# A change to a kernel

A Trainium2 kernel in raw Bass. Each change is traced through the code before it is run; then its result is given, and at the end why.

## The inputs

From the reference program:

~~~python
kernel_name = 'mk_gnn_resnorm_d2_gnn_r32_e8f6f0'
~~~

The reference program's inputs, by name, type and shape:

~~~text
x: float32 [512, 256]
src: int32 [16384]
dst: int32 [16384]
edge_attr_512: float32 [16384, 512]
L0_gnn_m0_w: float32 [512, 256]
L0_gnn_m0_b: float32 [256]
L0_gnn_m1_w: float32 [256, 256]
L0_gnn_m1_b: float32 [256]
L0_gnn_m2_w: float32 [256, 256]
L0_gnn_m2_b: float32 [256]
L0_gnn_d0_w: float32 [256, 1024]
L0_gnn_d0_b: float32 [1024]
L0_gnn_d1_w: float32 [1024, 1024]
L0_gnn_d1_b: float32 [1024]
L0_gnn_d2_w: float32 [1024, 256]
L0_gnn_d2_b: float32 [256]
L0_gnn_ln1_g: float32 [256]
L0_gnn_ln1_b: float32 [256]
L0_gnn_ln2_g: float32 [256]
L0_gnn_ln2_b: float32 [256]
L1_gnn_Wq: float32 [256, 256]
L1_gnn_Wk: float32 [256, 256]
L1_gnn_Wv: float32 [256, 256]
L1_gnn_O_w: float32 [256, 256]
L1_gnn_O_b: float32 [256]
L1_gnn_ln1_w: float32 [256]
L1_gnn_ln1_b: float32 [256]
L1_gnn_f1_w: float32 [256, 512]
L1_gnn_f1_b: float32 [512]
L1_gnn_f2_w: float32 [512, 256]
L1_gnn_f2_b: float32 [256]
L1_gnn_ln2_w: float32 [256]
L1_gnn_ln2_b: float32 [256]
L1_gnn_gru_w_ih: float32 [256, 768]
L1_gnn_gru_w_hh: float32 [256, 768]
L1_gnn_gru_b_ih: float32 [768]
L1_gnn_gru_b_hh: float32 [768]
~~~

## The kernel

This version passes the check below. Parts that the changes do not touch are left out, as marked.

~~~python
from contextlib import ExitStack
import concourse.bass as bass
from concourse import mybir
F32 = mybir.dt.float32
F32R = mybir.dt.float32r
BF16 = mybir.dt.bfloat16
FP16 = mybir.dt.float16
I32 = mybir.dt.int32
ALU = mybir.AluOpType
ACT = mybir.ActivationFunctionType
AX_X = mybir.AxisListType.X
P = 128
N = 512
H = 256
# ... lines 15 to 17 left out
HEADS = 8
DH = H // HEADS
BLK = 512
TB = BLK // P
NBLK = E // BLK
KE = EIN // P
KH = H // P
KD = D // P
NC = N // P
# ... lines 27 to 29 left out
SORT_BLOCKS = (4,) * 6 + (3,) * 2
SORTS = len(SORT_BLOCKS)
SORT_FIRST = tuple(sum(SORT_BLOCKS[:s]) for s in range(SORTS))
# ... lines 33 to 59 left out
def gnn_kernel(nc, x_rows_d, edges_d, src_d, dst_d, w0_d, w1_d, w2_d, m2b_d, cols_d, rows_d, d0_d, d1_d, d2_d,
               wqk_d, wv_d, wo_d, f1_d, f2_d, wih_d, whh_d, out_d):
    ctx = ExitStack()
    with ctx:
# ... lines 64 to 66 left out
        def sem(name):
            return ctx.enter_context(nc.semaphore(name))
# ... lines 69 to 154 left out
        part, part_late = w_raw[:, 2 * N:3 * N].bitcast(I32), w_hi_free[:, 0:N]
# ... lines 156 to 165 left out
        skip = sb("skip", [P, NC, H])
        xp = sb("xp", [P, NC, H])
        act_T = sb("act_T", [P, KH, N])
        bias_sum = sb("bias_sum", [P, 2, H])
        w_ih = sb("w_ih", [P, KH, 3 * H])
        w_hh = sb("w_hh", [P, KH, 3 * H])
# ... lines 172 to 194 left out
        gate_hi = sb("gate_hi", [P, KH, N], F32R)
        gate_lo = sb("gate_lo", [P, KH, N], F32R)
        gate_act_mem.close()
        mem[0] = second_mem
        qk_rows = sb("qk_rows", [P, NC, 2 * H])
        v_rows = sb("v_rows", [P, NC, H])
        cand = sb("cand", [P, NC, H])
        prod01 = sb("prod01", [P, 2, HEADS * HEADS * DH])
        probs = sb("probs", [P, NC, HEADS, HEADS])
        top = sb("top", [P, NC * HEADS])
        total = sb("total", [P, NC * HEADS])
        x1 = sb("x1", [P, NC, H])
        h_rows = sb("h_rows", [P, NC, H])
# ... lines 208 to 212 left out
        gru_hi = sb("gru_hi", [P, KH, 4 * H], F32R)
        gru_lo = sb("gru_lo", [P, KH, 4 * H], F32R)
        prod = (prod01[:, 0], prod01[:, 1], prod2[:], f1_T[:].rearrange("p k n -> p (k n)"))
        rz = prod01[:, 0].rearrange("p (c n) -> p c n", c=NC)
        one_less_z = prod01[:, 1, 0:NC * H].rearrange("p (c f) -> p c f", c=NC)
        kept = prod01[:, 1, NC * H:].rearrange("p (c f) -> p c f", c=NC)
# ... lines 219 to 226 left out
        SCORE_BANK, OUT_BANK = (2, 6, 2), (3, 1, 0)
        D0_BANK = (0, 1, 6, 7)
        D1_BANK = (4, 5, 2, 3)
        GRU_BANKS = (0, 4, 6, 0)
        NODE_HALF = (range(0, NC // 2), range(NC // 2, NC))
        NH = N // 2
        HALF = (slice(0, NH), slice(NH, N))
# ... lines 234 to 239 left out
        def row(name, lo=0, n=None):
            at, size = ROWS[name]
            return rows[:, at + lo:at + lo + (n or size)]
        def product_rows(c):
            return ps[:, 4 + c, 0:H]
        def sum_rows(c):
# ... lines 246 to 251 stand in the diff
            return bias_sum[:, i]
        def row_all(name):
            return row(name).rearrange("p (a f) -> p a f", a=1).to_broadcast([P, NC, H])
        x_loaded = [sem("x_loaded0"), sem("x_loaded1")]
        x0_loaded = [sem(f"x0_loaded{k}") for k in range(KE)]
        x0_hi_done, x0_lo_done = sem("x0_hi_done"), sem("x0_lo_done")
# ... lines 258 to 282 left out
        hat_ready, hat_turned, act_ready = sem("hat_ready"), sem("hat_turned"), sem("act_ready")
        skip_ready = sem("skip_ready")
        d0_done, d1_done, d2_done = sem("d0_done"), sem("d1_done"), sem("d2_done")
        gelu_out, gelu_split = sem("gelu_out"), sem("gelu_split")
        d1w_hi_done, d1w_split = sem("d1w_hi_done"), sem("d1w_split")
        d2w_hi_done, d2w_split = sem("d2w_hi_done"), sem("d2w_split")
# ... lines 289 to 298 stand in the diff
        gru_loaded, rz_done = sem("gru_loaded"), sem("rz_done")
        gru_done, rz_sig = sem("gru_done"), sem("rz_sig")
        cand_ready, cand_tanh = sem("cand_ready"), sem("cand_tanh")
        out_ready, out_stored = sem("out_ready"), sem("out_stored")
        dve_step = sem("dve_step")
        var_ready, rstd_ready, halves = sem("var_ready"), sem("rstd_ready"), sem("halves")
        W = [slice(g * KH * H, (g + 1) * KH * H) for g in range(4)]
        K_HALF = (slice(0, KE // 2), slice(KE // 2, KE))
# ... lines 307 to 323 left out
        def _(sp):
# ... lines 325 to 327 left out
            def reload(q):
                sort, c, n = CHUNKS[q]
                if c == 0:
                    past = SORT_FIRST[sort] + SORT_BLOCKS[sort]
                    for par in range(2):
                        sp.wait_ge(scattered[par], 64 * ((past + 1 - par) // 2))
# ... lines 334 to 347 left out
            sp.dma_start(m2b[:], m2b_d[:, 0:H].to_broadcast([P, H])).then_inc(m2b_loaded, 16)
# ... lines 349 to 369 left out
            sp.dma_start(rows[:], rows_d.to_broadcast([P, NROWS])).then_inc(rows_loaded, 16)
# ... lines 371 to 381 left out
        def _(pool):
# ... lines 383 to 425 left out
            norms = [0]
            def inverse_std(chunks):
                norms[0] += 1
                cs = slice(chunks[0], chunks[-1] + 1)
                pool.wait_ge(var_ready, norms[0])
                pool.tensor_tensor(rstd[:, cs], var_eps[:, cs], minus_half[:, cs], ALU.pow).then_inc(rstd_ready, 1)
# ... lines 432 to 434 left out
            inverse_std(NODE_HALF[0])
            inverse_std(NODE_HALF[1])
            pool.wait_ge(rows_loaded, 16)
            for i, (norm_bias, bias) in enumerate((("ln1_b", "d2_b"), ("t_ln1_b", "f2_b"))):
                pool.tensor_tensor(bias_sum[:, i], row(norm_bias), row(bias), ALU.add).then_inc(bias_sums, 2)
# ... lines 440 to 450 stand in the diff
            act.dma_start(dst_i[:], dst_d).then_inc(idx_loaded, 16)
            def round_x(b):
                for h in range(2):
                    if h == 0:
                        act.wait_ge(x_loaded[b % 2], 16 * ((b + 1) // 2))
# ... lines 456 to 458 left out
            def gelu(done, out_hi, bank, bias, rest_done, rests, hi_signal, signal, b, m):
                act.wait_ge(done, 2 * b + m + 1)
                nc.scalar.activation(out_hi[:, m], ps[:, bank], ACT.Gelu, bias=col(bias, m)).then_inc(hi_signal, 1)
                wait(act, rest_done, rests)
                nc.scalar.activation(m_out[:, m], ps[:, bank], ACT.Gelu, bias=col(bias, m)).then_inc(signal, 1)
# ... lines 464 to 467 left out
            def gelu_2(b, h):
# ... lines 469 to 471 left out
                two = slice(2 * h, 2 * h + 2)
# ... lines 473 to 499 left out
            def counts_zero(s):
                act.wait_ge(count_out, 2 * s + 2)
                for r in range(2):
                    fields = group_cnt[:, 2 * r:2 * r + 2]
                    nc.scalar.activation(fields, fields, ACT.Copy, scale=0.0).then_inc(count_zero, 1)
# ... lines 505 to 545 left out
            def affine(half, scale, bias):
                turned[0] += 1
                act.wait_ge(hat_turned, turned[0])
                for k in range(KH):
                    out, src = act_T[:, k, HALF[half]], turned_bank(half, k)
                    if scale:
                        nc.scalar.activation(out, src, ACT.Identity, bias=col(bias, k),
                                             scale=col(scale, k)).then_inc(act_ready, 1)
# ... lines 554 to 559 left out
            def gelu_split_out(i, out, bias, hi):
# ... lines 561 to 563 left out
                nc.scalar.activation(hi, out, ACT.Gelu, bias=bias).then_inc(gelu_out, 1)
# ... lines 565 to 567 left out
            for i in range(2 * KD):
# ... lines 569 to 575 left out
                gelu_split_out(i, ps[:, D0_BANK[m % 4], 0:NH], col("d0_b", m), d0_hi[:, m, HALF[half]])
            for m in range(KD):
# ... lines 578 to 581 left out
                if m in (3, 4):
                    act.wait_ge(d2_loaded, 16)
                    ks = slice((m - 3) * 4, (m - 3) * 4 + 4)
                    nc.scalar.activation(d2w_hi[:, ks], d2_w[:, ks], ACT.Copy).then_inc(d2w_hi_done, 1)
            act.wait_ge(bias_sums, 5)
            for out, at in ((b_hi_lo[0:33, 0:3 * H], span("b_ih")), (b_hi_lo[0:33, 3 * H:], (span("b_hh")[0] + 2 * H, span("b_hh")[1]))):
                nc.scalar.activation(out, rows[0:33, slice(*at)], ACT.Copy).then_inc(b_hi_done, 1)
            def qkv(c):
                act.wait_ge(qkv_done, c + 1)
                nc.scalar.activation(qk_rows[:, c], ps[:, c % 2], ACT.Copy).then_inc(qkv_out, 1)
                nc.scalar.activation(v_rows[:, c], ps[:, 4 + c % 2, 0:H], ACT.Copy).then_inc(qkv_out, 1)
            act.wait_ge(qkv_loaded, 32)
            nc.scalar.activation(wqk_turned[:].rearrange("p k (t d h) -> p (k t) d h", t=2, h=HEADS),
                                 wqk[:].rearrange("p k (t h d) -> p (k t) d h", t=2, h=HEADS),
# ... lines 596 to 604 stand in the diff
            affine(0, None, None)
            nc.scalar.activation(top[:, 0:1], cols[:, 0:1], ACT.Exp, scale=0.0)
# ... lines 607 to 624 stand in the diff
            for half in range(2):
                affine(half, "t_ln1_w", "t_ln1_b")
                for pair in range(2):
                    act.wait_ge(f1_done, 2 * half + pair + 1)
                    for m in (2 * pair, 2 * pair + 1):
                        nc.scalar.activation(f1_T[:, m, HALF[half]], ps[:, pair, (m % 2) * NH:(m % 2 + 1) * NH], ACT.Relu,
                                             bias=col("f1_b", m)).then_inc(f1_relu, 1)
            def gate_inputs(half):
                turned[0] += 1
                act.wait_ge(hat_turned, turned[0])
                for out in (gate_hi, act_T):
                    for k in range(KH):
                        nc.scalar.activation(out[:, k, HALF[half]], turned_bank(half, k), ACT.Identity,
                                             bias=col("t_ln2_b", k), scale=col("t_ln2_w", k)).then_inc(gate_act, 1)
            gate_inputs(0)
            for c in range(NC):
                act.wait_ge(rz_done, c + 1)
                nc.scalar.activation(rz[:, c], ps[:, GRU_BANKS[c]], ACT.Sigmoid)
                nc.scalar.activation(one_less_z[:, c], ps[:, GRU_BANKS[c], H:2 * H], ACT.Sigmoid,
                                     scale=-1.0).then_inc(rz_sig, 1)
# ... lines 645 to 649 left out
        def _(dve):
            def rest_x(b, h):
                dve.wait_ge(x_hi_done, 2 * b + h + 1)
                ks = K_HALF[h]
                nc.vector.tensor_tensor(x_lo[:, b % 2, ks], x_raw[:, b % 2, ks], x_hi[:, b % 2, ks].bitcast(F32),
                                        ALU.subtract).then_inc(x_lo_done, 1)
            def rest_w(g):
                dve.wait_ge(w_hi_done, g + 1)
                nc.vector.tensor_tensor(w_lo[:, W[g]], w_raw[:, W[g]], w_hi[:, W[g]].bitcast(F32),
                                        ALU.subtract).then_inc(w_split, 1)
# ... lines 660 to 672 left out
            def group_edges():
                dve.wait_ge(consts, 1)
                idx_wait()
                for size in sorted(set(SORT_BLOCKS), reverse=True):
                    sorts = [s for s in range(SORTS) if SORT_BLOCKS[s] == size]
                    first, past = SORT_FIRST[sorts[0]] * TB, (SORT_FIRST[sorts[-1]] + size) * TB
# ... lines 679 to 712 left out
            def group_tiles():
                one = slice(0, 1)
# ... lines 715 to 734 left out
            def pad_rows():
# ... lines 736 to 754 left out
                nc.vector.tensor_tensor(pad_place[:], pad_row[:], pad_n[:], ALU.add).then_inc(pads_placed, 1)
            def rest(hi, lo, signal, done, b, m):
                dve.wait_ge(signal, 2 * b + m + 1)
                nc.vector.tensor_tensor(lo[:, m], m_out[:, m], hi[:, m].bitcast(F32), ALU.subtract).then_inc(done, 1)
# ... lines 759 to 762 left out
            def biased(b, h):
# ... lines 764 to 766 left out
                nc.vector.tensor_tensor(m2_in[:, h].rearrange("p (t f) -> p t f", t=2),
                                        ps[:, (bank_y(b), 0)[h]].rearrange("p (t f) -> p t f", t=2),
                                        m2b[:].rearrange("p (a f) -> p a f", a=1).to_broadcast(two), ALU.add).then_inc(m2_biased, 1)
# ... lines 770 to 781 left out
            def rest_sorted(q):
                _, _, n = CHUNKS[q]
                dve.wait_ge(sorted_hi_done, q + 1)
                nc.vector.tensor_tensor(sorted_lo[:, q % 2, 0:n], sorted_raw[:, q % 2, 0:n, 0:H],
                                        sorted_hi[:, q % 2, 0:n].bitcast(F32), ALU.subtract).then_inc(sorted_ready, 1)
            def direct_hots(i, t):
# ... lines 788 to 790 left out
                nc.vector.tensor_scalar(direct_pack[:, i, t], iota[:, 0:2 * P], near, unit, ALU.is_equal,
                                        ALU.mult).then_inc(direct_hot_done, 1)
            def rest_direct(b, h):
                i, two = DIRECT.index(b), slice(2 * h, 2 * h + 2)
                dve.wait_ge(gelu2, 2 * b + h + 1)
                nc.vector.tensor_tensor(direct_lo[i][:, two], m2[:, b % 2, two, 0:H], direct_hi[i][:, two].bitcast(F32),
                                        ALU.subtract).then_inc(direct_split, 1)
            def add_counts(s, r, far):
# ... lines 799 to 808 left out
                nc.vector.tensor_tensor(into, into, field.rearrange("p (g n) -> p g n", g=2), ALU.add).then_inc(count_step, 1)
            def rest_x0(k):
# ... lines 811 to 814 left out
                nc.vector.tensor_tensor(x_lo[:, 0, k], x_raw[:, 0, k], x_hi[:, 0, k].bitcast(F32),
                                        ALU.subtract).then_inc(x_lo_done if k % 2 else x0_lo_done, 1)
# ... lines 817 to 894 left out
            def step(ins):
                steps[0] += 1
                ins.then_inc(dve_step, 1)
                return steps[0]
            def link(ins):
                dve.wait_ge(dve_step, step(ins))
            def variance(chunks):
                cs = slice(chunks[0], chunks[-1] + 1)
                for c in chunks:
                    ins = nc.vector.bn_aggr(mean_var[:, c], stats[:, c])
                link(ins)
                nc.vector.tensor_scalar(var_eps[:, cs], mean_var[:, cs, 1], LN_EPS, None, ALU.add).then_inc(var_ready, 1)
                norms[0] += 1
            def moments(chunks):
                variance(chunks)
                dve.wait_ge(rstd_ready, norms[0])
            norms = [0]
            def normed(src, out, c):
                return nc.vector.tensor_scalar(out[:, c], src[:, c], mean_var[:, c, 0:1], rstd[:, c:c + 1],
                                               ALU.subtract, ALU.mult)
            def sums_and_stats(chunks, done, product, add, behind_first=None):
                written = []
                for c in chunks:
                    dve.wait_ge(done, c + 1)
                    written.append(step(nc.vector.tensor_tensor(res[:, c], product(c), add[:, c], ALU.add)))
                    if behind_first and c == chunks[0]:
                        behind_first()
                for c, at in zip(chunks, written):
                    dve.wait_ge(dve_step, at)
                    ins = nc.vector.bn_stats(stats[:, c], res[:, c])
                link(ins)
            def norm(half, done, product, add, behind_first=None):
                sums_and_stats(NODE_HALF[half], done, product, add, behind_first)
                moments(NODE_HALF[half])
                hats_written(half, lambda c: normed(res, hat, c))
            hats = [0]
            def hats_written(half, one):
# ... lines 932 to 944 stand in the diff
                nc.vector.tensor_tensor(d1w_lo[:, m % 2], d1_w[:, :, m * P:(m + 1) * P], d1w_hi[:, m % 2].bitcast(F32),
                                        ALU.subtract).then_inc(d1w_split, 1)
            def rest_gelu(i, n, hi, lo):
                dve.wait_ge(gelu_out, i + 1)
                nc.vector.tensor_tensor(lo, d_T[:, i % 4, 0:n], hi.bitcast(F32), ALU.subtract).then_inc(gelu_split, 1)
            dve.wait_ge(direct_summed, 1)
            dve.wait_ge(early_loaded, 48)
            for half in range(2):
                written = []
                dve.wait_ge(group_summed, 2 * half + 2)
                for c in NODE_HALF[half]:
                    written.append(step(nc.vector.scalar_tensor_tensor(res[:, c], sum_rows(c), 1.0 / 30.0, x_rows[:, c],
                                                                       ALU.mult, ALU.add)))
                for c, at in zip(NODE_HALF[half], written):
                    dve.wait_ge(dve_step, at)
                    last = nc.vector.bn_stats(stats[:, c], res[:, c])
                    if c == NODE_HALF[1][0]:
                        last.then_inc(sums_read, 1)
                link(last)
                moments(NODE_HALF[half])
                hats_written(half, lambda c: normed(res, hat, c))
            for i in range(2 * KD):
                half, m = divmod(i, KD)
                rest_gelu(i, NH, d0_hi[:, m, HALF[half]], d0_lo[:, m, HALF[half]])
# ... lines 969 to 973 left out
            for m in range(KD):
# ... lines 975 to 980 left out
                if m == 5:
# ... lines 982 to 987 left out
                    nc.vector.tensor_tensor(ih, ih, hh, ALU.add).then_inc(bias_sums, 1)
                if m == 6:
                    dve.wait_ge(gru_loaded, 32)
                    ih, hh = (x[:, :, 0:2 * H] for x in (w_ih, w_hh))
                    nc.vector.tensor_tensor(ih, ih, hh, ALU.add).then_inc(rz_weights, 1)
                if m in (3, 4):
                    dve.wait_ge(d2w_hi_done, m - 2)
                    ks = slice((m - 3) * 4, (m - 3) * 4 + 4)
                    nc.vector.tensor_tensor(d2w_lo[:, ks], d2_w[:, ks], d2w_hi[:, ks].bitcast(F32),
                                            ALU.subtract).then_inc(d2w_split, 1)
            link(nc.vector.tensor_scalar(two_ones[0:33], ident[0:33], 0.0, None, ALU.mult))
            for at in (0, 32):
                nc.vector.tensor_scalar(two_ones[at:at + 1], ident[at:at + 1], 0.0, 1.0, ALU.mult, ALU.add).then_inc(b_split, 1)
            dve.wait_ge(b_hi_done, 2)
            lo = b_hi_lo[32:33]
            nc.vector.tensor_tensor(lo[:, 0:3 * H], rows[32:33, slice(*span("b_ih"))], lo[:, 0:3 * H].bitcast(F32),
                                    ALU.subtract).then_inc(b_split, 1)
            nc.vector.tensor_tensor(lo[:, 3 * H:], rows[32:33, span("b_hh")[0] + 2 * H:span("b_hh")[1]],
                                    lo[:, 3 * H:].bitcast(F32), ALU.subtract).then_inc(b_split, 1)
            dve.wait_ge(skip_ready, skips[0])
            def between_norms(chunks):
                marks = [step(nc.vector.scalar_tensor_tensor(res[:, c], res[:, c], mean_var[:, c, 0:1], row("ln2_g"),
                                                             ALU.subtract, ALU.mult)) for c in chunks]
                for i, c in enumerate(chunks):
                    dve.wait_ge(dve_step, marks[i])
                    marks[i] = step(nc.vector.scalar_tensor_tensor(res[:, c], res[:, c], rstd[:, c:c + 1], x_rows[:, c],
                                                                   ALU.mult, ALU.add))
                for i, c in enumerate(chunks):
                    dve.wait_ge(dve_step, marks[i])
                    ins = nc.vector.bn_stats(stats[:, c], res[:, c])
                link(ins)
            sums_and_stats(NODE_HALF[0], d2_done, product_rows, skip)
            moments(NODE_HALF[0])
            between_norms(NODE_HALF[0])
            moments(NODE_HALF[0])
            hats_written(0, lambda c: normed(res, xp, c))
            sums_and_stats(NODE_HALF[1], d2_done, product_rows, skip)
            moments(NODE_HALF[1])
# ... lines 1026 to 1088 stand in the diff
            link(nc.vector.tensor_tensor(view, sm, v, ALU.mult))
            nc.vector.tensor_reduce(x1[:, 3].rearrange("p (h d) -> p h d", h=HEADS), view, AX_X,
                                    ALU.add).then_inc(x1_ready, 1)
            dve.wait_ge(hat_ready, hats[0])
            for half in range(2):
                cs = slice(2 * half, 2 * half + 2)
                link(nc.vector.tensor_tensor(skip[:, cs], xp[:, cs], row_half(row("O_b")), ALU.add))
            dve.wait_ge(x1_ready, 1)
            dve.wait_ge(x1_out, NC - 1)
# ... lines 1098 to 1136 stand in the diff
            def out_written(c):
# ... lines 1138 to 1150 stand in the diff
            def w(n, k, m, part):
                at = ((0, KE, KE + KH)[n] + k) * H
                return part[:, at + m * P:at + (m + 1) * P]
            def passes(a_hi, a_lo, b_hi, b_lo):
                return (a_hi, b_hi), (a_hi, b_lo), (a_lo, b_hi)
            def layer_0(b, m):
# ... lines 1157 to 1294 left out
            hats = [0]
            acts = [0]
            def turn_rows(src, half):
                for i, c in enumerate(NODE_HALF[half]):
                    hats[0] += 1
                    pe.wait_ge(hat_ready, hats[0])
# ... lines 1301 to 1321 left out
            for i in range(2 * KD):
# ... lines 1323 to 1331 left out
                to_columns(d0_w, KH, m, act_T, half, ps[:, D0_BANK[m % 4], 0:NH]).then_inc(d0_done, 1)
# ... lines 1333 to 1346 left out
            for c in range(NC):
                for k in range(KD):
                    if c == 0:
                        pe.wait_ge(gelu_split, 2 * KD + k + 1)
                    e = slice(c * P, (c + 1) * P)
                    ops = passes(d1_hi[:, k, e], d1_lo[:, k, e], d2w_hi[:, k], d2w_lo[:, k])
                    for i, (a, b) in enumerate(ops):
                        last = nc.tensor.matmul(product_rows(c), a, b, start=(k == 0 and i == 0),
# ... lines 1355 to 1357 left out
            turned = [turn_rows(xp, 0), None]
            pe.wait_ge(qkv_loaded, 32)
            pe.wait_ge(wqk_ready, 1)
            def qkv(c):
                pe.wait_ge(act_ready, turned[c // 2])
                if c >= 2:
                    pe.wait_ge(qkv_out, 2 * c - 2)
                if c == NC - 1:
                    pe.wait_ge(wv_ready, 1)
                qk_w, v_w = (wqk, wv_turned) if c == NC - 1 else (wqk_turned, wv)
                for bank, weights, width in ((c % 2, qk_w, 2 * H), (4 + c % 2, v_w, H)):
                    for k in range(KH):
# ... lines 1370 to 1380 stand in the diff
            def gather(s):
                if s < NC - 1:
                    pe.wait_ge(x1_out, s + 1)
                else:
                    pe.wait_ge(x1_ready, 1)
                for c in range(NC):
                    last = nc.tensor.matmul(product_rows(c), count[:, s, c * P:(c + 1) * P], x1[:, s], start=(s == 0),
                                            stop=(s == NC - 1))
                    if s == NC - 1 and c % 2:
# ... lines 1390 to 1409 stand in the diff
                to_rows(act_T, KH, wo, half, o_done)
            turned = [turn_rows(hat, 0), None]
            for half in range(2):
                pe.wait_ge(act_ready, turned[half])
                for pair in range(2):
                    for m in (2 * pair, 2 * pair + 1):
                        last = to_columns(f1_w, KH, m, act_T, half, ps[:, pair, (m % 2) * NH:(m % 2 + 1) * NH])
                    last.then_inc(f1_done, 1)
                for c in NODE_HALF[half]:
# ... lines 1419 to 1422 left out
                    for k in range(4):
                        if c == NODE_HALF[half][0]:
                            pe.wait_ge(f1_relu, 4 * half + k + 1)
                        last = nc.tensor.matmul(product_rows(c), f1_T[:, k, c * P:(c + 1) * P], f2_w[:, k],
                                                start=(k == 0), stop=(k == 3))
                    last.then_inc(f2_done, 1)
            pe.wait_ge(gru_split, 2 * KH)
            pe.wait_ge(b_split, 4)
            def gate_biases(c):
                if GRU_BANKS[c] in GRU_BANKS[:c]:
                    first = GRU_BANKS.index(GRU_BANKS[c])
                    pe.wait_ge(rz_sig, first + 1)
# ... lines 1435 to 1438 left out
            def gates(c):
                bank = GRU_BANKS[c]
                e = slice(c * P, (c + 1) * P)
                pe.wait_ge(gate_act, 4 * (c // 2) + 2)
                for i, at in enumerate((0, 2 * H)):
                    n = slice(at, at + 2 * H)
                    for a, w_part in ((gate_hi, gru_hi), (gate_hi, gru_lo), (gate_lo, gru_hi)):
                        if i == 0 and a is gate_lo:
                            pe.wait_ge(gate_split, c // 2 + 1)
# ... lines 1448 to 1495 left out
~~~

## The check

Each version is built for the chip and then run in the instruction-level simulator with its race detector on. The run must end, and the outputs must be finite and agree with the reference within bounds. A version can fail by a data race, a semaphore race, a deadlock, NaN or inf, wrong values, a read of memory that it has not written, or a refusal by the build. The simulator fills memory that was never written with NaN and refuses most reads of bytes that still belong to an earlier tile.

## Change 1, to the kernel above

~~~diff
--- before.py
+++ after.py
@@ -246,6 +246,19 @@
             return group_sum[:, c]
         def turned_bank(half, k):
             return ps[:, 2 + half, k * NH:(k + 1) * NH]
+        def last_scores(heads):
+            q = qk_rows[:, 3, 0:H].rearrange("p (h a d) -> p h a d", h=HEADS, a=1)
+            k = qk_rows[:, 3, H:2 * H].rearrange("p (a g d) -> p a g d", a=1, g=HEADS)
+            part = [P, heads.stop - heads.start, HEADS, DH]
+            out = prod[3].rearrange("p (h g d) -> p h g d", h=HEADS, g=HEADS)
+            return out[:, heads], q[:, heads].to_broadcast(part), k.to_broadcast(part), ALU.mult
+        LOW_HEADS, HIGH_HEADS = slice(0, HEADS // 2), slice(HEADS // 2, HEADS)
+        def halves_of(c):
+            half = HEADS * H // 2
+            return prod[c][:, 0:half], prod[c][:, 0:half], prod[c][:, half:], ALU.add
+        def gate_rest(half):
+            part = (slice(None), slice(None), HALF[half])
+            return gate_lo[part], act_T[part], gate_hi[part].bitcast(F32), ALU.subtract
         def row_half(r):
             return r.rearrange("p (a f) -> p a f", a=1).to_broadcast([P, NC // 2, H])
         def bias_row(i):
@@ -289,10 +302,12 @@
         qkv_done, qkv_out = sem("qkv_done"), sem("qkv_out")
         scores_ready, exp_done = sem("scores_ready"), sem("exp_done")
         prod_ready, prod_summed = sem("prod_ready"), sem("prod_summed")
+        out_made, out_halved, scores_half = sem("out_made"), sem("out_halved"), sem("scores_half")
         x1_out, x1_ready, gathered = sem("x1_out"), sem("x1_ready"), sem("gathered")
         rz_weights = sem("rz_weights")
         gru_hi_done, gru_split = sem("gru_hi_done"), sem("gru_split")
-        gate_act, gate_split = sem("gate_act"), sem("gate_split")
+        gate_act, gate_split, kept_ready = sem("gate_act"), sem("gate_split"), sem("kept_ready")
+        gru_out_rows, kept_product = sem("gru_out_rows"), sem("kept_product")
         wqk_ready, wv_ready = sem("wqk_ready"), sem("wv_ready")
         bias_sums, b_hi_done, b_split = sem("bias_sums"), sem("b_hi_done"), sem("b_split")
         o_done, f1_done, f1_relu, f2_done = sem("o_done"), sem("f1_done"), sem("f1_relu"), sem("f2_done")
@@ -440,11 +455,35 @@
             for half in range(2):
                 inverse_std(NODE_HALF[half])
                 inverse_std(NODE_HALF[half])
+            pool.wait_ge(out_made, 1)
+            pool.tensor_tensor(*halves_of(0)).then_inc(out_halved, 1)
+            pool.wait_ge(qkv_out, 2 * NC)
+            pool.tensor_tensor(*last_scores(LOW_HEADS)).then_inc(scores_half, 1)
+            pool.wait_ge(out_made, 2)
+            pool.tensor_tensor(*halves_of(1)).then_inc(out_halved, 1)
+            pool.wait_ge(gru_hi_done, 2)
+            for k in range(KH):
+                hi, lo = gru_hi[:, k], gru_lo[:, k]
+                for w_in, at, n in ((w_ih, 0, 3 * H), (w_hh, 3 * H, H)):
+                    pool.tensor_tensor(lo[:, at:at + n], w_in[:, k, 3 * H - n:], hi[:, at:at + n].bitcast(F32),
+                                       ALU.subtract).then_inc(gru_split, 1)
             for _ in ("o", "f2"):
                 for half in range(2):
                     inverse_std(NODE_HALF[half])
+            def keep_part(c):
+                pool.wait_ge(rz_sig, c + 1)
+                pool.wait_ge(gru_out_rows, c // 2 + 1)
+                pool.tensor_tensor(kept[:, c], h_rows[:, c], rz[:, c, H:2 * H], ALU.mult).then_inc(kept_product, 1)
+                pool.wait_ge(kept_product, c + 1)
+                pool.tensor_tensor(kept[:, c], kept[:, c], xp[:, c], ALU.add).then_inc(kept_ready, 1)
             for c in range(NC):
-                inverse_std([c])
+                if c:
+                    inverse_std([c - 1])
+                keep_part(c)
+                if c == 0:
+                    pool.wait_ge(gate_act, 8)
+                    pool.tensor_tensor(*gate_rest(1)).then_inc(gate_split, 1)
+            inverse_std([NC - 1])
         @block.scalar
         def _(act):
             act.dma_start(src_i[:], src_d).then_inc(idx_loaded, 16)
@@ -596,9 +635,9 @@
                                  ACT.Copy).then_inc(wqk_ready, 1)
             nc.scalar.activation(wv_turned[:].rearrange("p k (d g) -> p k d g", g=HEADS),
                                  wv[:].rearrange("p k (g d) -> p k d g", g=HEADS), ACT.Copy).then_inc(wv_ready, 1)
-            def exponential(c, at):
+            def exponential(c, past, at):
                 act.wait_ge(scores_ready, at)
-                nc.scalar.activation(probs[:, c], probs[:, c], ACT.Exp, scale=float(DH) ** -0.5).then_inc(exp_done, 1)
+                nc.scalar.activation(probs[:, c:past], probs[:, c:past], ACT.Exp, scale=float(DH) ** -0.5).then_inc(exp_done, 1)
             def sums_out(c, at):
                 act.wait_ge(prod_summed, at)
                 nc.scalar.activation(x1[:, c], ps[:, OUT_BANK[c], 0:H], ACT.Copy).then_inc(x1_out, 1)
@@ -607,18 +646,17 @@
             qkv(0)
             qkv(1)
             affine(1, None, None)
-            exponential(0, 1)
-            exponential(1, 2)
+            exponential(0, 1, 1)
+            exponential(1, 2, 2)
             qkv(2)
             qkv(3)
-            sums_out(0, 3)
+            sums_out(0, 4)
+            exponential(2, 4, 3)
             act.wait_ge(rz_weights, 1)
             for w_in, at in ((w_ih, 0), (w_hh, 3 * H)):
                 n = 3 * H if at == 0 else H
                 nc.scalar.activation(gru_hi[:, :, at:at + n], w_in[:, :, 3 * H - n:], ACT.Copy).then_inc(gru_hi_done, 1)
-            exponential(2, 3)
             sums_out(1, 5)
-            exponential(3, 4)
             sums_out(2, 6)
             for half in range(2):
                 affine(half, None, None)
@@ -932,13 +970,17 @@
                 for c in NODE_HALF[half]:
                     one(c).then_inc(hat_ready, 1)
                 hats[0] += len(NODE_HALF[half])
-            def rows_after(half, weight, bias, add, hat_count):
+            def rows_after(half, weight, bias, add, hat_count, written=None):
                 dve.wait_ge(hat_ready, hat_count)
                 cs = slice(2 * half, 2 * half + 2)
                 out = skip if add else h_rows
                 link(nc.vector.tensor_tensor(out[:, cs], hat[:, cs], row_half(row(weight)), ALU.mult))
-                nc.vector.tensor_tensor(out[:, cs], out[:, cs], row_half(add if add else row(bias)), ALU.add).then_inc(skip_ready, 1)
-                skips[0] += 1
+                last = nc.vector.tensor_tensor(out[:, cs], out[:, cs], row_half(add if add else row(bias)), ALU.add)
+                if written:
+                    last.then_inc(written, 1)
+                else:
+                    last.then_inc(skip_ready, 1)
+                    skips[0] += 1
             skips = [0]
             def rest_d1w(m):
                 dve.wait_ge(d1w_hi_done, m + 1)
@@ -1026,63 +1068,63 @@
             between_norms(NODE_HALF[1])
             pairs = [P, HEADS, HEADS, DH]
             score_pairs = [P, DH, HEADS, HEADS]
-            def score_products(c):
+            def score_products(c, dims=slice(0, DH)):
                 dve.wait_ge(qkv_out, 2 * c + 1)
-                q = qk_rows[:, c, 0:H].rearrange("p (d h a) -> p d h a", h=HEADS, a=1).to_broadcast(score_pairs)
-                k = qk_rows[:, c, H:2 * H].rearrange("p (d a g) -> p d a g", a=1, g=HEADS).to_broadcast(score_pairs)
+                part = [P, dims.stop - dims.start, HEADS, HEADS]
+                q = qk_rows[:, c, 0:H].rearrange("p (d h a) -> p d h a", h=HEADS, a=1)[:, dims].to_broadcast(part)
+                k = qk_rows[:, c, H:2 * H].rearrange("p (d a g) -> p d a g", a=1, g=HEADS)[:, dims].to_broadcast(part)
                 view = prod[c].rearrange("p (d h g) -> p d h g", h=HEADS, g=HEADS)
-                return nc.vector.tensor_tensor(view, q, k, ALU.mult)
+                nc.vector.tensor_tensor(view[:, dims], q, k, ALU.mult).then_inc(prod_ready, 1)
             def scores(c, at):
                 dve.wait_ge(prod_summed, at)
                 part_sums = ps[:, SCORE_BANK[c], 0:H].rearrange("p (d r) -> p r d", d=4)
                 link(nc.vector.tensor_reduce(probs[:, c].rearrange("p h g -> p (h g)"), part_sums, AX_X, ALU.add))
             def each_g(t, c):
                 return t[:, c * HEADS:(c + 1) * HEADS].rearrange("p (r a) -> p r a", a=1).to_broadcast([P, HEADS, HEADS])
-            def less_top(c):
-                link(nc.vector.tensor_reduce(top[:, c * HEADS:(c + 1) * HEADS], probs[:, c], AX_X, ALU.max))
-                nc.vector.tensor_tensor(probs[:, c], probs[:, c], each_g(top, c), ALU.subtract).then_inc(scores_ready, 1)
-            def softmax(c, at):
+            def of_heads(t, c, past):
+                return t[:, c * HEADS:past * HEADS].rearrange("p (c h) -> p c h", h=HEADS)
+            def each_g(t, c, past):
+                one = t[:, c * HEADS:past * HEADS].rearrange("p (c h a) -> p c h a", h=HEADS, a=1)
+                return one.to_broadcast([P, past - c, HEADS, HEADS])
+            def less_top(c, past):
+                link(nc.vector.tensor_reduce(of_heads(top, c, past), probs[:, c:past], AX_X, ALU.max))
+                nc.vector.tensor_tensor(probs[:, c:past], probs[:, c:past], each_g(top, c, past),
+                                        ALU.subtract).then_inc(scores_ready, 1)
+            def softmax(c, past, at):
                 dve.wait_ge(exp_done, at)
-                one = slice(c * HEADS, (c + 1) * HEADS)
-                link(nc.vector.tensor_reduce(total[:, one], probs[:, c], AX_X, ALU.add))
+                one = slice(c * HEADS, past * HEADS)
+                link(nc.vector.tensor_reduce(of_heads(total, c, past), probs[:, c:past], AX_X, ALU.add))
                 link(nc.vector.reciprocal(total[:, one], total[:, one]))
-                link(nc.vector.tensor_tensor(probs[:, c], probs[:, c], each_g(total, c), ALU.mult))
+                link(nc.vector.tensor_tensor(probs[:, c:past], probs[:, c:past], each_g(total, c, past), ALU.mult))
             def out_products(c):
                 dve.wait_ge(qkv_out, 2 * c + 2)
                 sm = probs[:, c].rearrange("p h (g a) -> p g h a", a=1).to_broadcast(pairs)
                 v = v_rows[:, c].rearrange("p (g a d) -> p g a d", a=1, g=HEADS).to_broadcast(pairs)
                 return nc.vector.tensor_tensor(prod[c].rearrange("p (g h d) -> p g h d", h=HEADS, g=HEADS), sm, v, ALU.mult)
-            def halves_added(c, made):
-                dve.wait_ge(dve_step, made)
-                half = HEADS * H // 2
-                nc.vector.tensor_tensor(prod[c][:, 0:half], prod[c][:, 0:half], prod[c][:, half:],
-                                        ALU.add).then_inc(prod_ready, 1)
             dve.wait_ge(d2_done, NC)
-            moments(NODE_HALF[1])
-            score_products(0).then_inc(prod_ready, 1)
+            variance(NODE_HALF[1])
+            score_products(0, slice(0, DH // 2))
+            dve.wait_ge(rstd_ready, norms[0])
             hats_written(1, lambda c: normed(res, xp, c))
-            score_products(1).then_inc(prod_ready, 1)
+            score_products(0, slice(DH // 2, DH))
+            score_products(1)
             for c in range(2):
                 scores(c, c + 1)
-                less_top(c)
-                softmax(c, c + 1)
+                less_top(c, c + 1)
+                softmax(c, c + 1, c + 1)
                 if c == 0:
-                    out_made = step(out_products(c))
-            halves_added(0, out_made)
-            score_products(2).then_inc(prod_ready, 1)
-            out_products(1).then_inc(prod_ready, 1)
+                    out_products(0).then_inc(out_made, 1)
+            score_products(2)
+            out_products(1).then_inc(out_made, 1)
             dve.wait_ge(qkv_out, 2 * NC)
-            q = qk_rows[:, 3, 0:H].rearrange("p (h a d) -> p h a d", h=HEADS, a=1).to_broadcast(pairs)
-            k = qk_rows[:, 3, H:2 * H].rearrange("p (a g d) -> p a g d", a=1, g=HEADS).to_broadcast(pairs)
-            view = prod[3].rearrange("p (h g d) -> p h g d", h=HEADS, g=HEADS)
-            link(nc.vector.tensor_tensor(view, q, k, ALU.mult))
-            scores(2, 4)
-            less_top(2)
-            softmax(2, 3)
+            made = step(nc.vector.tensor_tensor(*last_scores(HIGH_HEADS)))
+            scores(2, 3)
+            dve.wait_ge(dve_step, made)
+            dve.wait_ge(scores_half, 1)
+            link(nc.vector.tensor_reduce(probs[:, 3], last_scores(slice(0, HEADS))[0], AX_X, ALU.add))
+            less_top(2, 4)
+            softmax(2, 4, 3)
             out_products(2).then_inc(prod_ready, 1)
-            link(nc.vector.tensor_reduce(probs[:, 3], view, AX_X, ALU.add))
-            less_top(3)
-            softmax(3, 4)
             sm = probs[:, 3].rearrange("p h (a g) -> p h a g", a=1).to_broadcast([P, HEADS, DH, HEADS])
             v = v_rows[:, 3].rearrange("p (a d g) -> p a d g", a=1, g=HEADS).to_broadcast([P, HEADS, DH, HEADS])
             view = prod[3].rearrange("p (h d g) -> p h d g", h=HEADS, d=DH)
@@ -1098,39 +1140,26 @@
             for half in range(2):
                 dve.wait_ge(gathered, half + 1)
                 hats_written(half, lambda c: nc.vector.tensor_tensor(hat[:, c], x1[:, c], product_rows(c), ALU.mult))
-            def rest_gru(k):
-                dve.wait_ge(gru_hi_done, 2)
-                hi, lo = gru_hi[:, k], gru_lo[:, k]
-                for w_in, at, n in ((w_ih, 0, 3 * H), (w_hh, 3 * H, H)):
-                    nc.vector.tensor_tensor(lo[:, at:at + n], w_in[:, k, 3 * H - n:], hi[:, at:at + n].bitcast(F32),
-                                            ALU.subtract).then_inc(gru_split, 1)
-            def rest_gate(half):
-                dve.wait_ge(gate_act, 4 * half + 4)
-                part = (slice(None), slice(None), HALF[half])
-                nc.vector.tensor_tensor(gate_lo[part], act_T[part], gate_hi[part].bitcast(F32),
-                                        ALU.subtract).then_inc(gate_split, 1)
-            rest_gru(0)
+            def rest_gate():
+                dve.wait_ge(gate_act, 4)
+                nc.vector.tensor_tensor(*gate_rest(0)).then_inc(gate_split, 1)
             for half in range(2):
                 norm(half, o_done, product_rows, skip)
                 rows_after(half, "t_ln1_w", None, bias_row(1), hats[0])
             for half in range(2):
                 dve.wait_ge(skip_ready, skips[0])
-                norm(half, f2_done, product_rows, skip, (lambda: rest_gru(1)) if half == 0 else (lambda: rest_gate(0)))
-                rows_after(half, "t_ln2_w", "t_ln2_b", None, hats[0])
-            dve.wait_ge(skip_ready, skips[0])
-            def keep_part(c):
-                dve.wait_ge(rz_sig, c + 1)
-                link(nc.vector.tensor_tensor(kept[:, c], h_rows[:, c], rz[:, c, H:2 * H], ALU.mult))
-                return step(nc.vector.tensor_tensor(kept[:, c], kept[:, c], xp[:, c], ALU.add))
+                norm(half, f2_done, product_rows, skip, rest_gate if half else None)
+                rows_after(half, "t_ln2_w", "t_ln2_b", None, hats[0], gru_out_rows)
             def candidate_in(c):
                 dve.wait_ge(gru_done, c + 1)
+                dve.wait_ge(rz_sig, c + 1)
                 bank = GRU_BANKS[c] + 1
                 link(nc.vector.tensor_tensor(cand[:, c], ps[:, bank, H:2 * H], rz[:, c, 0:H], ALU.mult))
                 nc.vector.tensor_tensor(cand[:, c], cand[:, c], ps[:, bank, 0:H], ALU.add).then_inc(cand_ready, 1)
-            def gru_out(c, kept_at):
+            def gru_out(c):
                 dve.wait_ge(cand_tanh, c + 1)
                 link(nc.vector.tensor_tensor(res[:, c], one_less_z[:, c], cand[:, c], ALU.mult))
-                dve.wait_ge(dve_step, kept_at)
+                dve.wait_ge(kept_ready, c + 1)
                 link(nc.vector.tensor_tensor(res[:, c], res[:, c], kept[:, c], ALU.add))
                 link(nc.vector.bn_stats(stats[:, c], res[:, c]))
                 variance([c])
@@ -1138,13 +1167,10 @@
                 dve.wait_ge(rstd_ready, norms[0])
                 normed(res, hat, c).then_inc(out_ready, 1)
             for c in range(NC):
-                kept_at = keep_part(c)
                 candidate_in(c)
-                if c == 0:
-                    rest_gate(1)
                 if c:
                     out_written(c - 1)
-                gru_out(c, kept_at)
+                gru_out(c)
             out_written(NC - 1)
         @block.tensor
         def _(pe):
@@ -1370,11 +1396,10 @@
                         last = nc.tensor.matmul(ps[:, bank, 0:width], act_T[:, k, c * P:(c + 1) * P], weights[:, k],
                                                 start=(k == 0), stop=(k == KH - 1))
                 last.then_inc(qkv_done, 1)
-            sums = [0]
-            def add_up(c, bank, parts=HEADS):
-                sums[0] += 1
-                pe.wait_ge(prod_ready, sums[0])
+            def add_up(c, bank, ready, counts, parts=HEADS):
                 for j in range(parts):
+                    if j * len(counts) % parts == 0:
+                        pe.wait_ge(ready, counts[j * len(counts) // parts])
                     last = nc.tensor.matmul(ps[:, bank, 0:H], ident[:], prod[c][:, j * H:(j + 1) * H],
                                             start=(j == 0), stop=(j == parts - 1))
                 last.then_inc(prod_summed, 1)
@@ -1390,20 +1415,21 @@
                         last.then_inc(gathered, 1)
             qkv(0)
             qkv(1)
-            add_up(0, SCORE_BANK[0])
+            add_up(0, SCORE_BANK[0], prod_ready, (1, 2))
             turned[1] = turn_rows(xp, 1)
-            add_up(1, SCORE_BANK[1])
+            add_up(1, SCORE_BANK[1], prod_ready, (3,))
             qkv(2)
             qkv(3)
-            add_up(0, OUT_BANK[0], HEADS // 2)
-            add_up(2, SCORE_BANK[2])
+            add_up(2, SCORE_BANK[2], prod_ready, (4,))
+            add_up(0, OUT_BANK[0], out_halved, (1,), HEADS // 2)
             pe.wait_ge(qkv_out, 2 * NC)
-            add_up(1, OUT_BANK[1])
+            add_up(1, OUT_BANK[1], out_halved, (2,), HEADS // 2)
             pe.wait_ge(count_step, 1 + 4 * COUNTS)
             gather(0)
-            add_up(2, OUT_BANK[2])
-            for s in range(1, NC):
-                gather(s)
+            gather(1)
+            add_up(2, OUT_BANK[2], prod_ready, (5,))
+            gather(2)
+            gather(3)
             pe.wait_ge(second_loaded, SECOND)
             for half in range(2):
                 pe.wait_ge(act_ready, turn_rows(hat, half))
~~~

### Trace

1. Hunks in order.
- Hunk 1 adds the helpers `last_scores`, `halves_of` and `gate_rest`, over `qk_rows`, `prod`, `gate_lo`, `act_T` and `gate_hi`.
- Hunk 2 adds six semaphores: `out_made`, `out_halved`, `scores_half`, `kept_ready`, `gru_out_rows`, `kept_product`.
- Hunk 3 gives Pool the head-half sums, half of chunk 3's score products, the `gru_lo` split, `gate_lo` half 1 and the `kept` parts.
- Hunks 4 and 5 widen `exponential` to a chunk range and reorder ACT.
- Hunk 6 lets `rows_after` signal `gru_out_rows`.
- Hunk 7 reworks DVE attention: chunk 0's scores in two halves, chunks 2 and 3 in one softmax.
- Hunks 8 and 9 remove `rest_gru` and `keep_part` from DVE and wait on Pool instead.
- Hunks 10 and 11 give `add_up` explicit semaphores and counts and reorder the PE calls.

2. Shapes in `last_scores`. `q` is [P,8,1,32], `q[:, heads]` is [P,4,1,32], broadcast to [P,4,8,32]. `k` [P,1,8,32] broadcasts to the same shape, and `out[:, heads]` matches. Chunk 3 uses the unturned `wqk` on PE (`c == NC - 1`), so the (h d) layout is right. `last_scores(slice(0, HEADS))[0]` is the whole [P,8,8,32] view, reduced to `probs[:, 3]`. Every Pool operand added is SBUF, so the Trainium skill's PSUM page, which bars GpSimd from PSUM, is respected. The subtractions into `gru_lo` and `gate_lo` are fp32 inputs with F32R output, as on DVE before; the Trainium skill does not separate the engines there.

3. `prod_ready` counts. DVE increments: chunk 0 dims 0:16 gives 1, dims 16:32 gives 2, `score_products(1)` 3, `score_products(2)` 4, `out_products(2)` 5. PE asks for (1,2), (3,), (4,), (5,). In `add_up(0, ..., (1, 2))` with 8 parts, `j * 2 % 8 == 0` holds at j=0 and j=4. Dims 0:16 fill 16*64 = 1024 columns, exactly parts 0 to 3. Does DVE need PE between the two halves? It waits only on `rstd_ready` from Pool, whose fourth inverse_std precedes `out_made`. No cycle.

4. `prod_summed` counts on PE: scores 0, 1 and 2 give 1, 2, 3; out sums 0, 1, 2 give 4, 5, 6. DVE waits `scores(c, c + 1)` and `scores(2, 3)`; ACT has `sums_out(0, 4)`, `(1, 5)`, `(2, 6)`. All agree.

5. PSUM banks.
- `add_up(2, SCORE_BANK[2])` writes bank 2, last read by `scores(0)`. It waits prod_ready 4, issued after that read was linked.
- `add_up(0, OUT_BANK[0])` writes bank 3, read earlier by `affine(1)`; PE already waited `act_ready` in `qkv(2)`. Meanwhile `scores(2)` reads bank 2, a different bank.
- Banks 1 and 0 follow `pe.wait_ge(qkv_out, 2 * NC)`.
- `gather(0)` opens banks 4 to 7. Bank 6 was read by `scores(1)`, before prod_ready 4. `add_up(2, OUT_BANK[2])` between gathers uses bank 0, so no open sum is cleared.

6. Pool's head-half sums. `out_products(0)` overwrites `prod[0]` after `scores(0)` waited prod_summed 1, so PE has finished reading. It increments `out_made`; Pool waits 1, adds the upper 1024 columns onto the lower, and increments `out_halved`. PE reads four parts after `out_halved` 1. Chunk 1 goes the same way with 2, `parts` = 4. The layout (g h d) makes the half split a sum over g, so four parts are the whole result.

7. Chunk 3's scores. Pool writes heads 0:4, DVE heads 4:8: disjoint. Both wait `qkv_out` 8. DVE waits `made` and `scores_half` 1 before the reduce. Pool's write to f1_T's bytes also follows `out_made` 1. What f1_T shared its bytes with earlier is in left-out lines.

8. Batched softmax. `less_top(2, 4)` follows linked writes of `probs[:, 2]` and `probs[:, 3]`. `of_heads` is [P,2,8], `each_g` [P,2,8,8]; the second definition of `each_g` replaces the first, and each later call has three arguments. `scores_ready` becomes 3, ACT's `exponential(2, 4, 3)` makes `exp_done` 3, and `softmax(2, 4, 3)` waits 3.

9. Deadlock around ACT's new order? `sums_out(0, 4)` stands before `exponential(2, 4, 3)`. It needs `add_up(0)` on PE, behind `add_up(2, SCORE)`, which needs prod_ready 4. DVE gives that after `softmax(1)`, fed by the earlier `exponential(1, 2, 2)`, and `qkv_out` 5. `out_halved` 1 needs only `out_made` 1. Then Pool's LOW product needs qkv_out 8, already issued on ACT. Chain ends. `gather(1)` waits x1_out 2, from `sums_out(1, 5)` after the gru_hi copies; those need `rz_weights`, given long before. `gather(2)` waits 3, after `add_up(2)`.

10. `gru_lo` on Pool. `gru_hi_done` 2 comes from ACT after it waited `rz_weights`, so DVE's in-place sum into `w_ih` is ordered too. Two chunks times two increments give 4, PE's `2 * KH`. The o-norm's inverse_std queues behind this, and nothing here depends on that norm.

11. `gate_split` now has two incrementing engines. Can Pool's increment meet PE's wait for 1 in place of DVE's? Pool reaches `gate_rest(1)` only after `keep_part(0)` waits rz_sig 1. That comes from ACT after rz_done 1, and the gates for chunk 0 wait `gate_split` 1 in the `i == 0` pass. The line raising `rz_done` is left out, but the sigmoid reads this complete sum. So DVE's increment met that wait first; the wait for 2 needs both. Values are disjoint halves of `gate_lo`.

12. `kept`. Pool waits `rz_sig` c+1 and `gru_out_rows` c//2+1; DVE gives 1 for half 0 and 2 for half 1, each the final write of `h_rows`. The Trainium skill's GPSIMD page says program order does not order the Q7 cores; here `kept_product` is waited between the two operations. `xp` was written by DVE long before `gru_out_rows`. The bytes of `kept` are columns 1024:2048 of `prod01[:, 1]`: last touched by Pool's own `halves_of(1)` as a reader, with PE's score sums finished before `out_products(1)`.

13. Removed waits. `skip_ready` after the f2 loop protected `h_rows`, now read only by Pool. `candidate_in` gained its own `rz_sig` wait. `gru_out` replaces `kept_at` by `kept_ready` c+1.

14. Pool's tail, by hand. c=0: keep_part(0), gate half 1. c=1: inverse_std([0]) needs variance(0) in `gru_out(0)`, which needs kept_ready 1, given. Then keep_part(1). DVE: candidate_in(1), out_written(0), gru_out(1) waiting kept_ready 2. Middle trips repeat; after keep_part(3), `inverse_std([NC - 1])` closes the last. Gate half 1 needs gate_act 8; ACT's second `gate_inputs` is left out. The old DVE also waited for it before gru_out(0), so it cannot depend on anything later than candidate_in(0), and Pool's wait holds up nothing earlier. Norm counts still match one to one.

15. Forecast. No fault was met. The riskiest new access is Pool's `gate_lo` half 1 with its shared semaphore, closed by `pool.wait_ge(rz_sig, c + 1)` in keep_part(0); the remaining doubt is left-out byte sharing and rz_done. The version is expected to pass.

Verdict before the run: it passes the check (chance of passing: 84 in 100).

### Result

The version passed the check.

## Why change 1 passed

A near version failed with a data race:

~~~text
RaceCondition: Single-core race (core 0)
READ(prod01) without proper synchronization with prior op WRITE(prod01) which is Activation instruction #554, but this READ is only synchronized with Activation instructions through #553.
Prior Instruction I-2103 : ACT Activation wait:S[rz_done]>=1 out=[dt.float32@prod01_set:[[4096, 128], [1, 512]]] in=[dt.float32@ps_set:[[4096, 128], [1, 512]], 0, 1, 0] func=ActivationFunctionType.Sigmoid 
Current Instruction I-3619 : DVE TensorTensor wait:S[gru_done]>=1 out=[dt.float32@cand_set:[[1024, 128], [1, 256]]] in=[dt.float32@ps_set+768:[[4096, 128], [1, 256]], dt.float32@prod01_set:[[4096, 128], [1, 256]]] op=AluOpType.mult  update:S[dve_step]++1
~~~

From that version to this one (the hunks that bear on the fault; 10 others are left out):

~~~diff
--- before.py
+++ after.py
@@ -1137,4 +1153,5 @@
             def candidate_in(c):
                 dve.wait_ge(gru_done, c + 1)
+                dve.wait_ge(rz_sig, c + 1)
                 bank = GRU_BANKS[c] + 1
                 link(nc.vector.tensor_tensor(cand[:, c], ps[:, bank, H:2 * H], rz[:, c, 0:H], ALU.mult))
~~~

The change could most easily have broken in `candidate_in`. The old DVE ran `keep_part(c)` first, and its `dve.wait_ge(rz_sig, c + 1)` also covered the later DVE read of `rz[:, c, 0:H]`. With `keep_part` moved to Pool, Pool's own wait on `rz_sig` orders Pool, not DVE.

The passing version puts `dve.wait_ge(rz_sig, c + 1)` into `candidate_in`, after `gru_done`. ACT raises `rz_sig` on the `one_less_z` sigmoid, issued after the `rz` sigmoid, and ACT's queue is strict FIFO by the PSUM page, so that count covers both writes.

The near version differs there by exactly this line. Its message names the pair: ACT I-2103, the sigmoid into `prod01` that waits `rz_done`, and DVE I-3619, which waits only `gru_done`, reads 256 columns of `prod01` and writes `cand`. DVE was ordered through ACT #553, and the write was #554. `gru_done`, as its wait shows, did not bring ACT #554 with it.

The rule, from the message and the code: a reader needs an ordering with the engine that wrote the bytes, and another engine's wait does not supply it unless the reader then waits on a signal which that engine raises afterwards. The other hunks of the near diff are left out here, and the message does not show them to bear on this race.

On a chip. No chip run of this version is shown, and a pass in the simulator leaves that open.

The trace in hindsight. Step 13 decided it, in one sentence: "`candidate_in` gained its own `rz_sig` wait." It did not name the read of `rz[:, c, 0:H]` that the wait protects, and step 15 ranked `gate_lo` as the riskiest access instead.

Step 3 is loose in "whose fourth inverse_std precedes `out_made`": the count DVE waits for there is 6, two single calls plus four in the loop. That sixth call also stands before Pool's wait on `out_made`, so the step's conclusion holds.

Steps 7, 11 and 14 rested on left-out lines (bytes under `f1_T`, the line raising `rz_done`, the second `gate_inputs`). The pass settles those for the simulator only.

To carry over. When a step is moved from one engine to another, list every later read or write on the old engine that its semaphore wait also covered, and check that each is still ordered, by a wait of its own or by another that covers it.
